# Part of the second-layernorm scale moved from GpSimd to VectorE, sequence slices 2 and 3 staged earlier, and expert-output gathers tracked per group of four tiles

A Trainium2 kernel in raw Bass, reviewed for correctness before it was run.

## The reference

~~~python
import numpy as np
import jax
import jax.numpy as jnp
def _softmax(x, axis=-1):
    return jax.nn.softmax(x, axis=axis)
def _gelu(x):
    return jax.nn.gelu(x, approximate=True)
def _silu(x):
    return jax.nn.silu(x)
def _sigmoid(x):
    return jax.nn.sigmoid(x)
def _layernorm(x, axis=-1, eps=1e-05):
    m = jnp.mean(x, axis=axis, keepdims=True)
    v = jnp.var(x, axis=axis, keepdims=True)
    return (x - m) / jnp.sqrt(v + eps)
def _scatter_add(tgt, idx, src, axis=0):
    return tgt.at[idx].add(src)
def _segment_sum(src, seg, n):
    return jax.ops.segment_sum(src, seg, n)
kernel_name = 'mk_seq_preln_d1_jaxref_r8_15c86d'
def setup_inputs(seed: int=0):
    np.random.seed(seed)
    _w = jnp.asarray
    def _L0_attn_setup():
        import jax, jax.numpy as jnp
        import numpy as np
        DIM = 128
        DIM_INNER = 192
        BATCH = 4
        SEQ = 512
        def log_g(x):
            return jnp.where(x >= 0, jnp.log(jax.nn.relu(x) + 0.5), -jax.nn.softplus(-x))
        def associative_scan_log(log_coeffs, log_values):
            a_star = jnp.cumsum(log_coeffs, axis=1)
            log_h0_plus_b = jax.lax.cumlogsumexp(log_values - a_star, axis=1)
            return a_star + log_h0_plus_b
        def _reference_tuple_inner(x, W_hg, b_hg, W_out, b_out, h0):
            seq_len = x.shape[1]
            hg = jnp.einsum('bsd,ed->bse', x, W_hg) + b_hg
            hidden, gate = jnp.split(hg, 2, axis=-1)
            log_coeffs = -jax.nn.softplus(gate)
            log_z = -jax.nn.softplus(-gate)
            log_values = log_z + log_g(hidden)
            prev_log_hidden = jnp.broadcast_to(log_g(h0)[None, None, :], (x.shape[0], 1, h0.shape[0]))
            log_values = jnp.concatenate([prev_log_hidden, log_values], axis=1)
            log_coeffs = jnp.pad(log_coeffs, ((0, 0), (1, 0), (0, 0)))
            log_out = associative_scan_log(log_coeffs, log_values)
            out = jnp.exp(log_out[:, -seq_len:])
            next_hidden = out[:, -1:]
            next_log_hidden = log_out[:, -1:]
            y = jnp.einsum('bsd,ed->bse', out, W_out) + b_out
            return (y, next_hidden, next_log_hidden)
        key = jax.random.key(seed)
        ks = jax.random.split(key, 6)
        s_in = 1.0 / np.sqrt(DIM)
        s_out = 1.0 / np.sqrt(DIM_INNER)
        return {'x': jax.random.normal(ks[0], (BATCH, SEQ, DIM), jnp.float32), 'W_hg': jax.random.normal(ks[1], (2 * DIM_INNER, DIM), jnp.float32) * s_in, 'b_hg': jnp.zeros((2 * DIM_INNER,), jnp.float32), 'W_out': jax.random.normal(ks[2], (DIM, DIM_INNER), jnp.float32) * s_out, 'b_out': jnp.zeros((DIM,), jnp.float32), 'h0': jax.random.normal(ks[3], (DIM_INNER,), jnp.float32)}
    _L0_attn_in = _L0_attn_setup()
    def _L0_ffn_setup():
        import jax, jax.numpy as jnp
        import numpy as np
        B, S, D, H, E, F, K = (2, 128, 128, 16, 8, 512, 2)
        EPS = 1e-05
        def _layernorm(x, g, b):
            mu = jnp.mean(x, axis=-1, keepdims=True)
            var = jnp.mean(jnp.square(x - mu), axis=-1, keepdims=True)
            return (x - mu) * jax.lax.rsqrt(var + EPS) * g + b
        key = jax.random.key(seed)
        ks = jax.random.split(key, 12)
        w = lambda k, shape: jax.random.normal(k, shape, dtype=jnp.float32) * 0.02
        return {'x': jax.random.normal(ks[0], (B, S, D), dtype=jnp.float32), 'ln1_g': jnp.ones((D,), jnp.float32), 'ln1_b': jnp.zeros((D,), jnp.float32), 'ln2_g': jnp.ones((D,), jnp.float32), 'ln2_b': jnp.zeros((D,), jnp.float32), 'Wq': w(ks[1], (D, D)), 'Wk': w(ks[2], (D, D)), 'Wv': w(ks[3], (D, D)), 'Wo': w(ks[4], (D, D)), 'Wg': w(ks[5], (D, E)), 'W1': w(ks[6], (E, D, F)), 'b1': jnp.zeros((E, F), jnp.float32), 'W2': w(ks[7], (E, F, D)), 'b2': jnp.zeros((E, D), jnp.float32)}
    _L0_ffn_in = _L0_ffn_setup()
    _d = {'L0_attn_x': _L0_attn_in['x'], 'L0_attn_W_hg': _L0_attn_in['W_hg'], 'L0_attn_b_hg': _L0_attn_in['b_hg'], 'L0_attn_W_out': _L0_attn_in['W_out'], 'L0_attn_b_out': _L0_attn_in['b_out'], 'L0_attn_h0': _L0_attn_in['h0'], 'L0_ffn_ln1_g': _L0_ffn_in['ln1_g'], 'L0_ffn_ln1_b': _L0_ffn_in['ln1_b'], 'L0_ffn_ln2_g': _L0_ffn_in['ln2_g'], 'L0_ffn_ln2_b': _L0_ffn_in['ln2_b'], 'L0_ffn_Wq': _L0_ffn_in['Wq'], 'L0_ffn_Wk': _L0_ffn_in['Wk'], 'L0_ffn_Wv': _L0_ffn_in['Wv'], 'L0_ffn_Wo': _L0_ffn_in['Wo'], 'L0_ffn_Wg': _L0_ffn_in['Wg'], 'L0_ffn_W1': _L0_ffn_in['W1'], 'L0_ffn_b1': _L0_ffn_in['b1'], 'L0_ffn_W2': _L0_ffn_in['W2'], 'L0_ffn_b2': _L0_ffn_in['b2']}
    _x0 = _d['L0_attn_x']
    _d['L0_attn_x'] = jax.random.normal(jax.random.fold_in(jax.random.key(seed), 1), (32, 256, 128), dtype=_x0.dtype)
    del _x0
    return _d
def reference(L0_attn_x, L0_attn_W_hg, L0_attn_b_hg, L0_attn_W_out, L0_attn_b_out, L0_attn_h0, L0_ffn_ln1_g, L0_ffn_ln1_b, L0_ffn_ln2_g, L0_ffn_ln2_b, L0_ffn_Wq, L0_ffn_Wk, L0_ffn_Wv, L0_ffn_Wo, L0_ffn_Wg, L0_ffn_W1, L0_ffn_b1, L0_ffn_W2, L0_ffn_b2):
    def _L0_attn_ref(x, W_hg, b_hg, W_out, b_out, h0):
        import jax, jax.numpy as jnp
        import numpy as np
        DIM = 128
        DIM_INNER = 192
        BATCH = 4
        SEQ = 512
        def log_g(x):
            return jnp.where(x >= 0, jnp.log(jax.nn.relu(x) + 0.5), -jax.nn.softplus(-x))
        def associative_scan_log(log_coeffs, log_values):
            a_star = jnp.cumsum(log_coeffs, axis=1)
            log_h0_plus_b = jax.lax.cumlogsumexp(log_values - a_star, axis=1)
            return a_star + log_h0_plus_b
        def _reference_tuple_inner(x, W_hg, b_hg, W_out, b_out, h0):
            seq_len = x.shape[1]
            hg = jnp.einsum('bsd,ed->bse', x, W_hg) + b_hg
            hidden, gate = jnp.split(hg, 2, axis=-1)
            log_coeffs = -jax.nn.softplus(gate)
            log_z = -jax.nn.softplus(-gate)
            log_values = log_z + log_g(hidden)
            prev_log_hidden = jnp.broadcast_to(log_g(h0)[None, None, :], (x.shape[0], 1, h0.shape[0]))
            log_values = jnp.concatenate([prev_log_hidden, log_values], axis=1)
            log_coeffs = jnp.pad(log_coeffs, ((0, 0), (1, 0), (0, 0)))
            log_out = associative_scan_log(log_coeffs, log_values)
            out = jnp.exp(log_out[:, -seq_len:])
            next_hidden = out[:, -1:]
            next_log_hidden = log_out[:, -1:]
            y = jnp.einsum('bsd,ed->bse', out, W_out) + b_out
            return (y, next_hidden, next_log_hidden)
        return _reference_tuple_inner(x, W_hg, b_hg, W_out, b_out, h0)[0]
    def _L0_ffn_ref(x, ln1_g, ln1_b, ln2_g, ln2_b, Wq, Wk, Wv, Wo, Wg, W1, b1, W2, b2):
        import jax, jax.numpy as jnp
        import numpy as np
        B, S, D, H, E, F, K = (2, 128, 128, 16, 8, 512, 2)
        EPS = 1e-05
        def _layernorm(x, g, b):
            mu = jnp.mean(x, axis=-1, keepdims=True)
            var = jnp.mean(jnp.square(x - mu), axis=-1, keepdims=True)
            return (x - mu) * jax.lax.rsqrt(var + EPS) * g + b
        Bb, Ss, Dd = x.shape
        Dh = Dd // H
        h = _layernorm(x, ln1_g, ln1_b)
        q = (h @ Wq).reshape(Bb, Ss, H, Dh)
        k = (h @ Wk).reshape(Bb, Ss, H, Dh)
        v = (h @ Wv).reshape(Bb, Ss, H, Dh)
        scores = jnp.einsum('bqhd,bkhd->bhqk', q, k) / jnp.sqrt(jnp.float32(Dh))
        attn = jax.nn.softmax(scores, axis=-1)
        ctx = jnp.einsum('bhqk,bkhd->bqhd', attn, v).reshape(Bb, Ss, Dd)
        x = x + ctx @ Wo
        m = _layernorm(x, ln2_g, ln2_b)
        xt = m.reshape(-1, Dd)
        T = xt.shape[0]
        probs = jax.nn.softmax(xt @ Wg, axis=-1)
        wts, idx = jax.lax.top_k(probs, K)
        wts = wts / jnp.sum(wts, axis=-1, keepdims=True)
        h1 = jax.nn.gelu(jnp.einsum('td,edf->etf', xt, W1) + b1[:, None, :])
        ye = jnp.einsum('etf,efd->etd', h1, W2) + b2[:, None, :]
        sel = ye[idx, jnp.arange(T)[:, None], :]
        moe_out = jnp.sum(wts[..., None] * sel, axis=1).reshape(Bb, Ss, Dd)
        return x + moe_out
    x = L0_attn_x
    x = x + _L0_attn_ref(_layernorm(x, axis=-1), L0_attn_W_hg, L0_attn_b_hg, L0_attn_W_out, L0_attn_b_out, L0_attn_h0)
    x = x + _L0_ffn_ref(_layernorm(x, axis=-1), L0_ffn_ln1_g, L0_ffn_ln1_b, L0_ffn_ln2_g, L0_ffn_ln2_b, L0_ffn_Wq, L0_ffn_Wk, L0_ffn_Wv, L0_ffn_Wo, L0_ffn_Wg, L0_ffn_W1, L0_ffn_b1, L0_ffn_W2, L0_ffn_b2)
    return x
_drawn_inputs = setup_inputs
def setup_inputs(seed=0):
    import zlib
    import numpy as np
    out = dict(_drawn_inputs(seed))
    spreads = {'L0_attn_b_hg': (0.0, 0.1),
     'L0_attn_b_out': (0.0, 0.1),
     'L0_ffn_ln1_g': (1.0, 0.6),
     'L0_ffn_ln1_b': (0.0, 0.8),
     'L0_ffn_ln2_g': (1.0, 0.6),
     'L0_ffn_ln2_b': (0.0, 0.8),
     'L0_ffn_b1': (0.0, 0.8),
     'L0_ffn_b2': (0.0, 0.28)}
    factors = {'L0_attn_h0': 3.165,
     'L0_ffn_Wq': 8.0,
     'L0_ffn_Wk': 8.0,
     'L0_ffn_Wv': 3.4,
     'L0_ffn_Wo': 3.972,
     'L0_ffn_W1': 3.478,
     'L0_ffn_W2': 3.185}
    for name, (base, spread) in spreads.items():
        noise = np.random.default_rng([zlib.crc32(name.encode()), seed]).standard_normal(out[name].shape)
        drawn = base * np.exp(spread * noise) if base else spread * noise
        out[name] = jnp.asarray(drawn.astype(out[name].dtype))
    for name, factor in factors.items():
        out[name] = (out[name] * factor).astype(out[name].dtype)
    return out
~~~

## The kernel before

This version passed the check below.

Parts that the change does not touch are left out, as marked.

~~~python
from contextlib import ExitStack
import numpy as np
import concourse.bass as bass
from concourse import mybir
ALU = mybir.AluOpType
ACT = mybir.ActivationFunctionType
AX = mybir.AxisListType
F32 = mybir.dt.float32
F16 = mybir.dt.float16
I32 = mybir.dt.int32
U32 = mybir.dt.uint32
P = 128
D = 128
NB, SL = 32, 256
T = NB * SL
NT = T // P
NG = NT // 4
DI = 192
HC = DI // 2
H, DH = 16, 8
NE, F = 8, 512
FC = F // P
BS = 256
# ... lines 24 to 29 left out
NBLK = BLK0[-1]
HN, HBLK = TILE0[1], BLK0[1]
EPS = 1e-5
MUL = 32.0
BIG = 3.0e38
C_ID = 0
C_MASK = C_ID + P
C_TRI = C_MASK + 5
C_KEY = C_TRI + P
C_END = C_KEY + NE
# ... lines 40 to 61 left out
def layer_kernel(nc, x, w_hg, b_hg, w_out, b_out, h0, g1, be1, g2, be2, wq, wk, wv, wo, wg, w1, b1,
# ... lines 63 to 65 left out
    xs = nc.dram_tensor("expert_in", (NBLK * BS, D), F32, kind="Internal").ap()
    ys = nc.dram_tensor("expert_out", (NBLK * BS, D), F32, kind="Internal").ap()
    ctx = ExitStack()
    with ctx:
        def sb(name, shape, dt=F32):
            return ctx.enter_context(nc.sbuf_tensor(name, shape, dt))
        def sem(name):
            return ctx.enter_context(nc.semaphore(name))
        bank = [ctx.enter_context(nc.psum_tensor(f"bank{k}", [P, 512], F32)) for k in range(8)]
        cst = sb("cst", [P, C_END])
        ident = cst[:, C_ID:C_ID + P]
        mask = [cst[:, C_MASK + j:C_MASK + j + 1] for j in range(5)]
        sel = sb("sel", [P, 5, 4, P], F16)
        blkn = sb("blkn", [1, NBLK])
        ones = sb("ones", [P, P])
        X = sb("X", [P, NT, D])
        HT = sb("HT", [P, T])
        MH = HT[:, :].rearrange("p (n d) -> p n d", d=D)
        Z = sb("Z", [P, NT, D])
        zflat = Z[:, :, :].rearrange("p n d -> p (n d)")
        mom = sb("mom", [P, 4, 6])
        ssum, sdif, sm2, sq = (sb(n, [P, 4]) for n in ("ssum", "sdif", "sm2", "sq"))
        mean, var, vare, rstd, var2, r12 = ([sb(f"{n}{s}", [P, 4]) for s in range(2)] for n in
                                            ("mean", "var", "vare", "rstd", "var2", "r12"))
        nmr = [sb(f"nmr{s}", [P, 4]) for s in range(2)]
        epsc = sb("epsc", [P, 4])
        mhalf = sb("mhalf", [P, 4])
        xh = [sb(f"xh{s}", [P, 4, D]) for s in range(2)]
        whg = sb("whg", [P, 4, HC])
        bhg = sb("bhg", [HC, 4])
        nbg = sb("nbg", [HC, 2])
        wout = sb("wout", [HC + 1, 2, D])
        h0s = sb("h0s", [HC, 2])
        h0g = sb("h0g", [HC, 2])
        h0t = sb("h0t", [HC, 2])
        aff = sb("aff", [P, 4])
        wqk = sb("wqk", [P, 2, D])
        wvo = sb("wvo", [P, 2, D])
        wgs = sb("wgs", [P, NE])
        b1s = sb("b1s", [P, NE * FC])
        b2s = sb("b2s", [P, NE, D])
        wst = [sb(f"wst{s}", [P, F]) for s in range(2)]
        w1h, w1l, w2h, w2l = (sb(n, [P, NE, F], F16) for n in ("w1h", "w1l", "w2h", "w2l"))
        KM = [sb(f"KM{s}", [P, 4, 4, SL], F16) for s in range(2)]
        VA = [sb(f"VA{s}", [P, 2, H, 32]) for s in range(2)]
        arena = sb("arena", [P, 6976])
        at = [0]
        def view(n, dt=F32):
            words = n if dt == F32 else n // 2
            v = arena[:, at[0]:at[0] + words]
            at[0] += words
            assert at[0] <= 6976
            return v if dt == F32 else v.bitcast(dt)
        def flat4(buf):
            return buf[:, :, :].rearrange("p a d -> p (a d)")
# ... lines 121 to 130 left out
        KA = view(1024, F16).rearrange("p (g t) -> p g t", g=4)
        QA = [v.rearrange("p (g t) -> p g t", g=4) for v in (view(1024, F16), flat4(xh[0]).bitcast(F16))]
        QM = [view(1024, F16).rearrange("p (g t) -> p g t", g=4) for _ in range(2)]
        nmax = view(2 * H).rearrange("p (t h) -> p t h", t=2)
        nmt = [view(SL, F16) for _ in range(2)]
        PT = [view(512) for _ in range(4)]
        CT = view(1024).rearrange("p (g t) -> p g t", g=4)
        rden = view(2 * H).rearrange("p (t h) -> p t h", t=2)
        CN = view(2 * D).rearrange("p (t d) -> p t d", t=2)
        CNT = view(SL)
        at[0] = 0
        MT = [view(512) for _ in range(2)]
        at[0] = 1024
        by_pair = [view(HN * NE) for _ in range(9)]
        by_token = [view(HN) for _ in range(9)]
        w_2, dif = by_token[5:7]
        tot, off, nblk, endb, cnti = (view(NE) for _ in range(5))
# ... lines 148 to 154 left out
        XB = [view(2 * D).rearrange("p (h d) -> p h d", h=2) for _ in range(4)]
# ... lines 156 to 159 left out
        GH = [view(FC * BS, F16) for _ in range(2)]
        GL = [view(FC * BS, F16) for _ in range(2)]
        YB = [view(2 * D).rearrange("p (h d) -> p h d", h=2) for _ in range(2)]
# ... lines 163 to 170 left out
        dve_own = sem("dve_own")
        pool_own = sem("pool_own")
        zero_ready = sem("zero_ready")
        rows_clear = sem("rows_clear")
        ones_ready = sem("ones_ready")
        row_ones = sem("row_ones")
        preset = sem("preset")
        norm1 = sem("norm1")
        rs1 = sem("rs1")
        xh1 = sem("xh1")
        tp1 = sem("tp1")
        xt_ready = sem("xt_ready")
        hg_done = sem("hg_done")
        act_gates = sem("act_gates")
        relu_done = sem("relu_done")
        g_ready = sem("g_ready")
        v_ready = sem("v_ready")
        scan_done = sem("scan_done")
        y_done = sem("y_done")
        x1_ready = sem("x1_ready")
        norm3 = sem("norm3")
        rs3 = sem("rs3")
        xh3 = sem("xh3")
        nmr_ready = sem("nmr_ready")
        z_ready = sem("z_ready")
        tp3 = sem("tp3")
        ht_ready = sem("ht_ready")
        htb_ready = sem("htb_ready")
        qk_done = sem("qk_done")
        v_done = sem("v_done")
        hi_ready = sem("hi_ready")
        lo_ready = sem("lo_ready")
        va_ready = sem("va_ready")
        selk_done = sem("selk_done")
        ka_ready = sem("ka_ready")
        km_ready = sem("km_ready")
        selq_done = sem("selq_done")
# ... lines 208 to 237 left out
        exp6 = sem("exp6")
        idx_ready = sem("idx_ready")
        tab_ready = sem("tab_ready")
        route_done = sem("route_done")
        scattered = [sem(f"scattered{k}") for k in range(2)]
        xb_in = [sem(f"xb_in{k}") for k in range(4)]
        tp7 = sem("tp7")
        xmh_ready = sem("xmh_ready")
        xml_ready = sem("xml_ready")
        up_done = sem("up_done")
        gelu_done = sem("gelu_done")
        gl_ready = sem("gl_ready")
        down_done = sem("down_done")
        yb_ready = sem("yb_ready")
        yb_out = [sem(f"yb_out{k}") for k in range(2)]
        gat_in = [sem(f"gat_in{k}") for k in range(1 + GRP0[2] - GRP0[1])]
        comb = sem("comb")
        o_out = [sem(f"o_out{k}") for k in range(2)]
        den_ready = sem("den_ready")
        xm_own = sem("xm_own")
        gh_own = sem("gh_own")
        cmb_own = sem("cmb_own")
        NPAR = 18
        def flat(ap):
            return ap.rearrange("p a d -> p (a d)")
        def tile(buf, n):
            return flat(buf[:, bass.ds(n, 1), :])
        def tiles(buf, i):
            return buf[:, bass.ds(4 * i, 4), :]
        def cols(buf, i, n):
            return buf[:, bass.ds(i * n, n)]
# ... lines 269 to 271 left out
        def two_by_two(eng, n, body, lo=0):
            for i in range(2 * (lo == 0)):
                body(i, i)
            with eng.Fori(max(lo // 2, 1), n // 2) as r:
                for s in range(2):
                    body(2 * r + s, s)
        def peeled(eng, n, body):
            body(1, 1)
            body(2, 0)
            with eng.Fori(1, (n - 2) // 2) as r:
                for s in range(2):
                    body(2 * r + 1 + s, 1 - s)
        def sequences(eng, first, body):
            last = SEQ0[1 if first == 0 else 2] - 1
            body(first, 0, tail=False)
            body(first + 1, 1)
            with eng.Fori(first // 2 + 1, last // 2) as r:
                for s in range(2):
                    body(2 * r + s, s)
            body(last - 1, 0, front=False)
            body(last, 1, front=False, nxt=False)
        def skewed(eng, n, first, second, lo=0):
            first(lo, 0)
            for i in range(2 * (lo == 0)):
                first(i + 1, 1 - i)
                second(i, i)
            with eng.Fori(max(lo // 2, 1), (n - 2) // 2) as r:
                for s in range(2):
                    first(2 * r + s + 1, 1 - s)
# ... lines 301 to 320 left out
        def _(sp):
# ... lines 322 to 345 left out
            par(b2s[:, :, :], b2.rearrange("(a e) d -> a e d", a=1).broadcast_to([P, NE, D]))
            with sp.Fori(1, NG // 2) as r:
                for s in range(2):
                    sp.wait_ge(x_in[s], 16 * r)
# ... lines 350 to 355 left out
            for k in range(2 * NE):
# ... lines 357 to 359 left out
                if k < NE:
                    sp.dma_start(wst[k % 2][:, :], w1[e]).then_inc(wst_in[k % 2], 16)
                else:
                    sp.dma_start(wst[k % 2][:, :].rearrange("p (c f) -> p c f", c=FC),
                                 w2[e].rearrange("(c f) d -> f c d", f=P)).then_inc(wst_in[k % 2], 16)
            def store_block(b, s):
                sp.wait_ge(yb_ready, b + 1)
                sp.dma_start(ys[bass.ds(b * BS, BS), :].rearrange("(h p) d -> p h d", p=P), YB[s])\
                  .then_inc(yb_out[s], 16)
            blocks(sp, 0, lambda b, q: store_block(b, q % 2))
            for i in range(NG):
                sp.wait_ge(comb, i + 1)
                sp.dma_start(out_tok[:, 4 * i:4 * i + 4, :], ob[i % 2]).then_inc(o_out[i % 2], 16)
            for s in range(2):
                sp.wait_ge(o_out[s], 16 * NG // 2)
        @block.gpsimd
        def _(pool):
            nc.gpsimd.memset(zero, 0.0).then_inc(zero_ready, 1)
            nc.gpsimd.memset(mhalf[:, :], -0.5).then_inc(preset, 1)
            nc.gpsimd.memset(epsc[:, :], EPS).then_inc(preset, 1)
            nc.gpsimd.memset(ones[:, :], 1.0).then_inc(ones_ready, 1)
            for s in range(2):
                nc.gpsimd.memset(VA[s][:, :, :, :], 0.0).then_inc(pool_own, 1)
            pool.wait_ge(pool_own, 2)
            for s in range(2):
                nc.gpsimd.memset(VA[s][:, :, :, DH:DH + 1], 1.0).then_inc(preset, 1)
            pool.wait_ge(preset, 4)
            def rsqrt(i, s, ready, done):
                pool.wait_ge(ready, i + 1)
                nc.gpsimd.tensor_tensor(rstd[s][:, :], vare[s][:, :], mhalf[:, :], ALU.pow).then_inc(done, 1)
            two_by_two(pool, NG, lambda i, s: rsqrt(i, s, norm1, rs1))
            def values_step(i, s):
                for u in range(2):
                    pool.wait_ge(g_ready, 2 * i + u + 1)
                    nc.gpsimd.tensor_tensor(zg[s][:, u, :], zg[s][:, u, :], hv[s][:, u, :], ALU.mult)\
                        .then_inc(v_ready, 1)
            two_by_two(pool, NG, values_step)
            def rsqrt_twice(i, s):
                used(pool, z_ready, i - 1)
                rsqrt(i, s, norm3, pool_own)
                k = 5 * i + 2
                pool.wait_ge(pool_own, k + 1)
                nc.gpsimd.tensor_tensor(var2[s][:, :], var[s][:, :], rstd[s][:, :], ALU.mult).then_inc(pool_own, 1)
                pool.wait_ge(pool_own, k + 2)
                nc.gpsimd.tensor_tensor(var2[s][:, :], var2[s][:, :], rstd[s][:, :], ALU.mult).then_inc(pool_own, 1)
                pool.wait_ge(pool_own, k + 3)
                nc.gpsimd.tensor_tensor(var2[s][:, :], var2[s][:, :], epsc[:, :], ALU.add).then_inc(pool_own, 1)
                pool.wait_ge(pool_own, k + 4)
                nc.gpsimd.tensor_tensor(r12[s][:, :], var2[s][:, :], mhalf[:, :], ALU.pow).then_inc(pool_own, 1)
                pool.wait_ge(pool_own, k + 5)
                nc.gpsimd.tensor_tensor(r12[s][:, :], r12[s][:, :], rstd[s][:, :], ALU.mult).then_inc(rs3, 1)
            two_by_two(pool, NG, rsqrt_twice)
            def slice_step(b, s):
                nc.gpsimd.tensor_copy(htb[s], cols(HT, b, SL)).then_inc(htb_ready, 1)
            pool.wait_ge(ht_ready, 1)
            pool.wait_ge(rows_clear, 16 * (NBLK * BS // 512))
            slice_step(0, 0)
            slice_step(1, 1)
            for k in range(2 * NE):
                whi, wlo = (w1h, w1l) if k < NE else (w2h, w2l)
                e, src = k % NE, wst[k % 2][:, :]
                pool.wait_ge(wst_in[k % 2], 16 * (k // 2 + 1))
                nc.gpsimd.tensor_copy(whi[:, e, :], src).then_inc(wsplit, 1)
                pool.wait_ge(wsplit, 2 * k + 1)
                nc.gpsimd.tensor_tensor(wlo[:, e, :], src, whi[:, e, :], ALU.subtract).then_inc(wsplit, 1)
            pool.wait_ge(ht_ready, NG)
            def next_slice(b, s):
                pool.wait_ge(v_done, b - 1)
                slice_step(b, s)
            with pool.Fori(1, SEQ0[1] // 2) as r:
                for s in range(2):
                    next_slice(2 * r + s, s)
            def norm5_step(i, s):
                rsqrt(i, s, norm5, rs5)
                nc.gpsimd.tensor_tensor(tiles(X, i), tiles(X, i), tiles(Z, i), ALU.add).then_inc(base_ready, 1)
            def scatter(n):
                for k in range(2):
                    pool.indirect_dma_start(xs, bass.IndirectOffsetOnAxis(idx[:, k, n:n + 1], 0),
                                            MH[:, n, :], None).then_inc(scattered[n // HN], 16)
            two_by_two(pool, GRP0[1], norm5_step)
            pool.wait_ge(lg_done, GRP0[1])
            next_slice(SEQ0[1], 0)
            next_slice(SEQ0[1] + 1, 1)
            pool.wait_ge(mh_ready, GRP0[1])
            pool.wait_ge(idx_ready, 1)
            for n in range(HN):
                scatter(n)
                b = SEQ0[1] + 2 + n // 4
                if n % 4 == 3 and b < NB:
                    next_slice(b, b % 2)
            two_by_two(pool, NG, norm5_step, lo=GRP0[1])
            pool.wait_ge(mh_ready, NG)
            pool.wait_ge(idx_ready, 2)
            for n in range(HN, NT):
                scatter(n)
            pool.wait_ge(base_ready, NG)
            pool.wait_ge(scattered[0], 32 * HN)
            pool.wait_ge(scattered[1], 32 * (NT - HN))
            for part in range(2):
                for s in range(2):
                    pool.wait_ge(yb_out[s], 8 * BLK0[part + 1])
                for n in range(TILE0[part], TILE0[part + 1]):
                    done = gat_in[1 + (n - HN) // 4 if part else 0]
                    for k in range(2):
                        pool.indirect_dma_start(gat[k][:, n, :], None, ys[0:BS * BLK0[part + 1], :],
                                                bass.IndirectOffsetOnAxis(idx[:, k, n:n + 1], 0))\
                            .then_inc(done, 16)
        @block.scalar
        def _(act):
            def copy(dst, src):
                return nc.scalar.activation(dst, src, ACT.Copy)
            def evac1(i, s):
                act.wait_ge(tp1, i + 1)
                copy(cols(HT, i, 512), bank[6 + s][:, :]).then_inc(xt_ready, 1)
            two_by_two(act, NG, evac1)
            act.wait_ge(bias_ready, 1)
            nc.scalar.activation(h0g[:, :], h0s[:, :], ACT.Sigmoid).then_inc(act_gates, 1)
            def gates(i, s):
                used(act, scan_done, 4 * (i - 1))
                for u in range(2):
                    act.wait_ge(hg_done, 2 * i + u + 1)
                    H_, G_ = bank[2 * u][0:HC, :], bank[2 * u + 1][0:HC, :]
# ... lines 482 to 485 left out
            gates(0, 0)
            peeled(act, NG, gates)
            gates(NG - 1, 1)
            def evac3(i, s):
                act.wait_ge(nmr_ready, i + 1)
                for t in range(4):
                    last = nc.scalar.activation(tile(Z, 4 * i + t), tile(X, 4 * i + t), ACT.Identity,
                                                bias=nmr[s][:, t:t + 1], scale=rstd[s][:, t:t + 1])
                last.then_inc(z_ready, 1)
                act.wait_ge(tp3, i + 1)
                nc.scalar.activation(cols(HT, i, 512), bank[6 + s][:, :], ACT.Identity,
                                     bias=aff[:, 1:2], scale=aff[:, 0:1]).then_inc(ht_ready, 1)
            two_by_two(act, NG, evac3)
            def front_hi(n, s):
                act.wait_ge(qk_done, n + 1)
# ... lines 501 to 585 left out
            def experts(b, q):
                if exists(b + 3):
                    x_hi(b + 3, (q + 3) % 4)
                if exists(b + 2):
                    gelu(b + 2, q % 2)
            act.wait_ge(scattered[0], 32 * HN)
            for q in range(4):
                load_block(q, q)
            blocks(act, -3, experts, second_part=lambda: act.wait_ge(scattered[1], 32 * (NT - HN)))
        @block.vector
        def _(dve):
            V = nc.vector
            count = [0]
            for s in range(2):
                V.memset(ot[s][HC:HC + 1, :, :], 1.0).then_inc(row_ones, 1)
            def moments(i, s, buf, base, done):
                k = base + 3 * i
                for t in range(4):
# ... lines 604 to 607 left out
                V.tensor_tensor(sdif[:, :], mom[:, :, 1], mom[:, :, 4], ALU.subtract)
                V.tensor_tensor(sm2[:, :], mom[:, :, 2], mom[:, :, 5], ALU.add).then_inc(dve_own, 1)
                dve.wait_ge(dve_own, k + 2)
                V.tensor_scalar(mean[s][:, :], ssum[:, :], 0.5, None, ALU.mult)
                V.scalar_tensor_tensor(sq[:, :], sdif[:, :], 0.25, sdif[:, :], ALU.mult, ALU.mult)
                V.tensor_scalar(sm2[:, :], sm2[:, :], 1.0 / D, None, ALU.mult).then_inc(dve_own, 1)
                dve.wait_ge(dve_own, k + 3)
                V.tensor_tensor(var[s][:, :], sm2[:, :], sq[:, :], ALU.add)
                V.scalar_tensor_tensor(vare[s][:, :], sm2[:, :], EPS, sq[:, :], ALU.add, ALU.add).then_inc(done, 1)
            def normed(i, s, buf, rs, done, dst=None, src=None):
                for t in range(4):
                    last = V.tensor_scalar(xh[s][:, t, :] if dst is None else tile(dst, 4 * i + t),
                                           tile(buf, 4 * i + t), mean[s][:, t:t + 1],
                                           (src or rstd)[s][:, t:t + 1], ALU.subtract, ALU.mult)
                if done is not None:
                    last.then_inc(done, 1)
            def moments1(i, s):
                dve.wait_ge(x_in[s], 8 * (i - s) + 16)
                moments(i, s, X, 0, norm1)
            def normed1(i, s):
                dve.wait_ge(rs1, i + 1)
                used(dve, tp1, i - 1)
                normed(i, s, X, rs1, xh1)
            skewed(dve, NG, moments1, normed1)
            dve.wait_ge(const_in, 16)
            dve.wait_ge(params_in, 16 * NPAR)
            V.tensor_scalar(nbg[:, :], bhg[:, 2:4], -1.0, None, ALU.mult)
            V.tensor_scalar(h0t[:, :], h0s[:, :], 0.0, None, ALU.max).then_inc(bias_ready, 1)
            own1 = 3 * NG
            dve.wait_ge(act_gates, 1)
            V.scalar_tensor_tensor(h0g[:, :], h0g[:, :], 0.5, h0t[:, :], ALU.min, ALU.add).then_inc(dve_own, 1)
            dve.wait_ge(dve_own, own1 + 1)
            def gates(i, s):
                for u in range(2):
                    dve.wait_ge(act_gates, 2 * i + u + 2)
                    V.tensor_scalar(hv[s][:, u, :], bank[2 * u][0:HC, :], bhg[:, u:u + 1], 0.0,
                                    ALU.add, ALU.max).then_inc(relu_done, 1)
                    dve.wait_ge(relu_done, 2 * i + u + 1)
                    V.scalar_tensor_tensor(hv[s][:, u, :], sh[s][:, u, :], 0.5, hv[s][:, u, :],
                                           ALU.min, ALU.add).then_inc(g_ready, 1)
            def scans(i, s):
                for u in range(2):
                    dve.wait_ge(v_ready, 2 * i + u + 1)
                    for b in range(2):
                        t = slice(SL * b, SL * b + SL)
                        V.tensor_tensor_scan(ot[s][0:HC, u, t], ag[s][:, u, t], zg[s][:, u, t],
                                             h0g[:, u:u + 1], ALU.mult, ALU.add).then_inc(scan_done, 1)
            def add_y(i, s):
                dve.wait_ge(y_done, i + 1)
                V.tensor_tensor(tiles(X, i), bank[4 + s][:, :].rearrange("p (n d) -> p n d", d=D),
                                tiles(X, i), ALU.add).then_inc(x1_ready, 1)
            def recurrence(i, s):
                gates(i, s)
                add_y(i - 1, 1 - s)
                scans(i, s)
            gates(0, 0)
            scans(0, 0)
            peeled(dve, NG, recurrence)
            recurrence(NG - 1, 1)
            add_y(NG - 1, 1)
            def moments3(i, s):
                dve.wait_ge(x1_ready, i + 1)
                moments(i, s, X, own1 + 1, norm3)
            def normed3(i, s):
                dve.wait_ge(rs3, i + 1)
                used(dve, tp3, i - 1)
                used(dve, z_ready, i - 1)
                V.scalar_tensor_tensor(nmr[s][:, :], mean[s][:, :], -1.0, rstd[s][:, :],
                                       ALU.mult, ALU.mult).then_inc(nmr_ready, 1)
                normed(i, s, X, rs3, xh3, src=r12)
            skewed(dve, NG, moments3, normed3)
            own3 = own1 + 1 + 3 * NG
            def front_lo(n, s):
                dve.wait_ge(hi_ready, n + 1)
                V.scalar_tensor_tensor(lo[s], hi[s], -1.0, bank[7][:, :], ALU.mult, ALU.add)\
                    .then_inc(lo_ready, 1)
            def front_v(n, s):
                dve.wait_ge(v_done, n + 1)
                used(dve, pv_done, 16 * (n - 1))
                V.tensor_copy(VA[s][:, :, :, 0:DH],
                              bank[6][:, 0:2 * D].rearrange("p (k h d) -> p k h d", k=2, d=DH))\
                    .then_inc(va_ready, 1)
            def front_mask(n, s):
                dve.wait_ge(ka_ready, 2 * n + 2)
                used(dve, st_done, 16 * (n - 1))
                for j in range(4):
                    last = V.tensor_scalar(KM[s][:, :, j, :], KA, mask[j], None, ALU.mult)
                last.then_inc(km_ready, 1)
            def max_chunk(n, c):
# ... lines 697 to 701 left out
                if c in (11, 15):
                    half, k = c // 15, H // 2 * (1 + c // 15)
                    dve.wait_ge(nmt_done, 2 * n + half + 1)
                    V.tensor_scalar(nmt[half][0:k, :], bank[6][0:k, 0:SL], 1.0 / MUL, None, ALU.mult)\
                        .then_inc(nmt_ready, 1)
            def tail_norm(m):
                for qt in range(2):
# ... lines 709 to 712 left out
                    V.tensor_tensor(CN[:, qt, :].rearrange("p (h d) -> p h d", d=DH), src[:, :, 0:DH],
                                    rden[:, qt, :, None].broadcast_to([P, H, DH]), ALU.mult)\
                        .then_inc(cn_ready, 1)
            def tail_copy(m):
                dve.wait_ge(cnt_done, m + 1)
                V.tensor_copy(CNT, bank[6][:, 0:SL]).then_inc(cnt_ready, 1)
            def tail_out(m):
                dve.wait_ge(wo_done, m + 1)
                z2 = Z[:, bass.ds(2 * m, 2), :]
                V.tensor_tensor(z2, bank[7][:, 0:2 * D].rearrange("p (n d) -> p n d", d=D), z2, ALU.add)\
                    .then_inc(x3_ready, 1)
            def attention(b, s, front=True, nxt=True, tail=True):
# ... lines 725 to 727 left out
                    max_chunk(n, 0)
                    max_chunk(n, 1)
                if tail:
                    tail_norm(b - 1)
                for c in range(2, 16):
                    if nxt:
                        max_chunk(n, c)
                    if tail and c == 3:
                        tail_copy(b - 1)
                    if tail and c == 4:
                        tail_out(b - 1)
                    if nxt and c == 4:
                        front_v(n, 1 - s)
                    if front and c == 6:
                        front_lo(b + 2, s)
            dve.wait_ge(preset, 4)
            dve.wait_ge(ht_ready, NG)
            def moments5(i, s):
                dve.wait_ge(x3_ready, 2 * i + 2)
                moments(i, s, Z, base5, norm5)
            def normed5(i, s):
                dve.wait_ge(rs5, i + 1)
                used(dve, tp5, i - 1)
                used(dve, mh_ready, i - 1)
                normed(i, s, Z, rs5, xh5)
            k = [own3]
            def step(ins):
                ins.then_inc(dve_own, 1)
                k[0] += 1
                dve.wait_ge(dve_own, k[0])
            def by_tile(v):
# ... lines 759 to 761 left out
            def route(part):
# ... lines 763 to 769 left out
                keys = cst[:, None, C_KEY:C_KEY + NE].broadcast_to([P, nt, NE])
                dve.wait_ge(lg_done, GRP0[part + 1])
                dve.wait_ge(ones_ready, 1)
                step(V.tensor_copy(lg, bank[0][:, NE * TILE0[part]:NE * TILE0[part + 1]]))
                for src, oh, m, r in ((lg, oh1, m1, r1), (l2, oh2, m2, r2)):
                    step(V.tensor_reduce(m, by_tile(src), AX.X, ALU.max))
                    step(V.tensor_tensor(by_tile(key), by_tile(src), over_e(m), ALU.is_equal))
                    step(V.tensor_tensor(by_tile(key), by_tile(key), keys, ALU.mult))
                    step(V.tensor_reduce(r, by_tile(key), AX.X, ALU.max))
                    step(V.tensor_tensor(by_tile(oh), by_tile(key), over_e(r), ALU.is_equal))
                    if src is lg:
                        step(V.scalar_tensor_tensor(l2, oh1, -BIG, lg, ALU.mult, ALU.add))
                V.tensor_tensor(dif, m2, m1, ALU.subtract).then_inc(dif_ready, 1)
                step(V.tensor_tensor(by_expert(ohs).rearrange("p e n -> p n e"), by_tile(oh1), by_tile(oh2), ALU.add))
                V.tensor_reduce(tot, by_expert(ohs), AX.X, ALU.add).then_inc(tot_ready, 1)
                step(V.tensor_tensor_scan(cum, ones[:, 0:1].broadcast_to([P, NE * nt]), ohs, 0.0, ALU.mult, ALU.add))
                step(V.tensor_tensor(cum, cum, ohs, ALU.subtract))
                dve.wait_ge(cnt_sum, part + 1)
                step(V.tensor_scalar(cntn[:, :], bank[1][:, 0:NE], float(BS - 1), None, ALU.add))
                step(V.tensor_scalar(cntn[:, :], cntn[:, :], BS.bit_length() - 1, None, ALU.logical_shift_right))
                step(V.tensor_copy(nblk, cntn[:, :]))
                step(V.tensor_tensor_scan(endb, ones[:, 0:NE], nblk, float(BLK0[part]), ALU.mult, ALU.add))
                step(V.tensor_tensor(off, endb, nblk, ALU.subtract))
                step(V.scalar_tensor_tensor(off, off, float(BS), bank[2][:, 0:NE], ALU.mult, ALU.add))
                step(V.tensor_tensor(off, off, by_expert(cum)[:, :, 0], ALU.subtract))
                step(V.tensor_tensor(by_expert(dst), by_expert(cum), off[:, :, None].broadcast_to([P, NE, nt]), ALU.add))
                for q, (oh, df) in enumerate(((oh1, d1f), (oh2, d2f))):
                    step(V.tensor_tensor(by_tile(prd), by_tile(oh), by_expert(dst).rearrange("p e n -> p n e"), ALU.mult))
# ... lines 798 to 804 left out
                dve.wait_ge(exp6, part + 1)
                step(V.tensor_scalar(w_1, w_2, 1.0, None, ALU.add))
                step(V.reciprocal(wts[:, 0, of_tiles], w_1))
                V.tensor_tensor(wts[:, 1, of_tiles], w_2, wts[:, 0, of_tiles], ALU.mult).then_inc(route_done, 1)
                for done in (idx_ready, tab_ready, route_done):
                    dve.wait_ge(done, part + 1)
            for part in range(2):
                first, last = SEQ0[part], SEQ0[part + 1] - 1
                for h in range(2):
                    V.memset(nmt[h], 0.0)
# ... lines 815 to 823 left out
                tail_out(last)
                base5 = k[0] - 3 * GRP0[part]
                skewed(dve, GRP0[part + 1], moments5, normed5, lo=GRP0[part])
                k[0] += 3 * (GRP0[part + 1] - GRP0[part])
                route(part)
            def x_lo(b, s):
                dve.wait_ge(xmh_ready, b + 1)
                used(dve, xml_ready, b)
                V.tensor_scalar(xm, bank[s][:, 0:BS], aff[:, 2:3], aff[:, 3:4], ALU.mult, ALU.add)\
                    .then_inc(xm_own, 1)
                dve.wait_ge(xm_own, b + 1)
# ... lines 835 to 841 left out
            def y_out(b, s):
                e = dve.value_load(blke[0:1, bass.ds(b, 1)], min_val=0, max_val=NE - 1)
                dve.wait_ge(down_done, b + 1)
                used(dve, yb_out[s], 8 * (b - s))
                V.tensor_tensor(YB[s], bank[6 + s][:, 0:2 * D].rearrange("p (h d) -> p h d", d=D),
                                b2s[:, bass.ds(e, 1), :].broadcast_to([P, 2, D]), ALU.add).then_inc(yb_ready, 1)
            def experts(b, q):
                if exists(b + 3):
                    x_lo(b + 3, (q + 1) % 2)
                if exists(b + 1):
                    split(b + 1, (q + 1) % 2)
                if exists(b - 1):
                    y_out(b - 1, (q + 1) % 2)
            blocks(dve, -3, experts)
            y_out(NBLK - 1, 1)
            dve.wait_ge(base_ready, NG)
            for i in range(NG):
                if i < GRP0[1]:
                    dve.wait_ge(gat_in[0], 32 * HN)
                else:
                    dve.wait_ge(gat_in[1 + i - GRP0[1]], 32 * 4)
                used(dve, comb, i)
                for t in range(4):
                    n = 4 * i + t
                    last = V.scalar_tensor_tensor(cmb[:, t, :], gat[0][:, n, :], wts[:, 0, n:n + 1],
                                                  X[:, n, :], ALU.mult, ALU.add)
                last.then_inc(cmb_own, 1)
                if i >= 2:
                    dve.wait_ge(o_out[i % 2], 16 * (i // 2))
                dve.wait_ge(cmb_own, i + 1)
                for t in range(4):
                    n = 4 * i + t
                    last = V.scalar_tensor_tensor(ob[i % 2][:, t, :], gat[1][:, n, :], wts[:, 1, n:n + 1],
                                                  cmb[:, t, :], ALU.mult, ALU.add)
                last.then_inc(comb, 1)
        @block.tensor
        def _(pe):
            def mm(dst, lhsT, rhs, start=True, stop=True):
                return nc.tensor.matmul(dst, lhsT, rhs, start=start, stop=stop)
            def transposes(bk, src, done):
                for t in range(4):
                    last = nc.tensor.transpose(bk[:, P * t:P * t + P], src[:, t, :], ident)
                last.then_inc(done, 1)
            pe.wait_ge(const_in, 16)
            def tp1_step(i, s):
                pe.wait_ge(xh1, i + 1)
                used(pe, xt_ready, i - 1)
                transposes(bank[6 + s], xh[s], tp1)
            two_by_two(pe, NG, tp1_step)
            pe.wait_ge(params_in, 16 * NPAR)
            pe.wait_ge(row_ones, 2)
# ... lines 893 to 899 left out
            def y_step(i, s):
# ... lines 901 to 907 left out
                last.then_inc(y_done, 1)
            skewed(pe, NG, hidden_gate, y_step)
            def tp3_step(i, s):
                pe.wait_ge(xh3, i + 1)
                used(pe, ht_ready, i - 1)
                transposes(bank[6 + s], xh[s], tp3)
            two_by_two(pe, NG, tp3_step)
            def banks_free(n):
                if n == 0:
                    pe.wait_ge(ht_ready, NG)
                elif n == SEQ0[1]:
                    pe.wait_ge(route_done, 1)
# ... lines 920 to 927 left out
            def proj_v(n, s, tail=False, second=False):
# ... lines 929 to 932 left out
                for kt in range(2):
                    last = mm(bank[6][:, P * kt:P * kt + P], htb[s][:, P * kt:P * kt + P], wvo[:, 0, :])
                last.then_inc(v_done, 1)
            def rows(n, parts, bk, half, done):
                for gi in range(2):
                    g = 2 * half + gi
                    for k, (sl, src) in enumerate(parts):
                        last = mm(bk[:, SL * gi:SL * gi + SL], sel[:, sl, g, :], src,
                                  start=k == 0, stop=k == len(parts) - 1)
                last.then_inc(done, 1)
            q_, k_ = slice(0, SL), slice(SL, 2 * SL)
            def sel_k(n, s):
# ... lines 945 to 1137 left out
def kernel(**inputs):
# ... lines 1139 to 1168 left out
    args = [nc.dram_tensor(k, v.shape, mybir.dt.from_np(v.dtype), kind="ExternalInput").ap()
            for k, v in arrays.items()]
    args.append(nc.dram_tensor("out", (NB, SL, D), F32, kind="ExternalOutput").ap())
# ... lines 1172 to 1174 left out
~~~

## The change

The scale for the two stacked layernorms is computed in closed form: VectorE forms `var*(1+EPS) + EPS*EPS` and GpSimd raises it to -0.5, replacing a chain of five dependent GpSimd steps after the first rsqrt. GpSimd also copies sequence slice 2 in the middle of the weight-split loop and slice 3 right after it, so the attention front need not wait for all the weights. The final combine waits for the gathers of its own four tiles instead of the whole first part. The `epsc` constant and its preset increment disappear.

~~~diff
--- before.py
+++ after.py
@@ -87,9 +87,8 @@
         ssum, sdif, sm2, sq = (sb(n, [P, 4]) for n in ("ssum", "sdif", "sm2", "sq"))
         mean, var, vare, rstd, var2, r12 = ([sb(f"{n}{s}", [P, 4]) for s in range(2)] for n in
                                             ("mean", "var", "vare", "rstd", "var2", "r12"))
         nmr = [sb(f"nmr{s}", [P, 4]) for s in range(2)]
-        epsc = sb("epsc", [P, 4])
         mhalf = sb("mhalf", [P, 4])
         xh = [sb(f"xh{s}", [P, 4, D]) for s in range(2)]
         whg = sb("whg", [P, 4, HC])
         bhg = sb("bhg", [HC, 4])
@@ -188,8 +187,9 @@
         scan_done = sem("scan_done")
         y_done = sem("y_done")
         x1_ready = sem("x1_ready")
         norm3 = sem("norm3")
+        var2_ready = sem("var2_ready")
         rs3 = sem("rs3")
         xh3 = sem("xh3")
         nmr_ready = sem("nmr_ready")
         z_ready = sem("z_ready")
@@ -249,9 +249,9 @@
         gl_ready = sem("gl_ready")
         down_done = sem("down_done")
         yb_ready = sem("yb_ready")
         yb_out = [sem(f"yb_out{k}") for k in range(2)]
-        gat_in = [sem(f"gat_in{k}") for k in range(1 + GRP0[2] - GRP0[1])]
+        gat_in = [sem(f"gat_in{k}") for k in range(NG)]
         comb = sem("comb")
         o_out = [sem(f"o_out{k}") for k in range(2)]
         den_ready = sem("den_ready")
         xm_own = sem("xm_own")
@@ -375,16 +375,15 @@
         @block.gpsimd
         def _(pool):
             nc.gpsimd.memset(zero, 0.0).then_inc(zero_ready, 1)
             nc.gpsimd.memset(mhalf[:, :], -0.5).then_inc(preset, 1)
-            nc.gpsimd.memset(epsc[:, :], EPS).then_inc(preset, 1)
             nc.gpsimd.memset(ones[:, :], 1.0).then_inc(ones_ready, 1)
             for s in range(2):
                 nc.gpsimd.memset(VA[s][:, :, :, :], 0.0).then_inc(pool_own, 1)
             pool.wait_ge(pool_own, 2)
             for s in range(2):
                 nc.gpsimd.memset(VA[s][:, :, :, DH:DH + 1], 1.0).then_inc(preset, 1)
-            pool.wait_ge(preset, 4)
+            pool.wait_ge(preset, 3)
             def rsqrt(i, s, ready, done):
                 pool.wait_ge(ready, i + 1)
                 nc.gpsimd.tensor_tensor(rstd[s][:, :], vare[s][:, :], mhalf[:, :], ALU.pow).then_inc(done, 1)
             two_by_two(pool, NG, lambda i, s: rsqrt(i, s, norm1, rs1))
@@ -395,39 +394,34 @@
                         .then_inc(v_ready, 1)
             two_by_two(pool, NG, values_step)
             def rsqrt_twice(i, s):
                 used(pool, z_ready, i - 1)
-                rsqrt(i, s, norm3, pool_own)
-                k = 5 * i + 2
-                pool.wait_ge(pool_own, k + 1)
-                nc.gpsimd.tensor_tensor(var2[s][:, :], var[s][:, :], rstd[s][:, :], ALU.mult).then_inc(pool_own, 1)
-                pool.wait_ge(pool_own, k + 2)
-                nc.gpsimd.tensor_tensor(var2[s][:, :], var2[s][:, :], rstd[s][:, :], ALU.mult).then_inc(pool_own, 1)
-                pool.wait_ge(pool_own, k + 3)
-                nc.gpsimd.tensor_tensor(var2[s][:, :], var2[s][:, :], epsc[:, :], ALU.add).then_inc(pool_own, 1)
-                pool.wait_ge(pool_own, k + 4)
-                nc.gpsimd.tensor_tensor(r12[s][:, :], var2[s][:, :], mhalf[:, :], ALU.pow).then_inc(pool_own, 1)
-                pool.wait_ge(pool_own, k + 5)
-                nc.gpsimd.tensor_tensor(r12[s][:, :], r12[s][:, :], rstd[s][:, :], ALU.mult).then_inc(rs3, 1)
+                rsqrt(i, s, norm3, rs3)
+                pool.wait_ge(var2_ready, i + 1)
+                nc.gpsimd.tensor_tensor(r12[s][:, :], var2[s][:, :], mhalf[:, :], ALU.pow).then_inc(rs3, 1)
             two_by_two(pool, NG, rsqrt_twice)
             def slice_step(b, s):
                 nc.gpsimd.tensor_copy(htb[s], cols(HT, b, SL)).then_inc(htb_ready, 1)
             pool.wait_ge(ht_ready, 1)
             pool.wait_ge(rows_clear, 16 * (NBLK * BS // 512))
             slice_step(0, 0)
             slice_step(1, 1)
+            def next_slice(b, s):
+                pool.wait_ge(v_done, b - 1)
+                slice_step(b, s)
             for k in range(2 * NE):
                 whi, wlo = (w1h, w1l) if k < NE else (w2h, w2l)
                 e, src = k % NE, wst[k % 2][:, :]
                 pool.wait_ge(wst_in[k % 2], 16 * (k // 2 + 1))
                 nc.gpsimd.tensor_copy(whi[:, e, :], src).then_inc(wsplit, 1)
                 pool.wait_ge(wsplit, 2 * k + 1)
                 nc.gpsimd.tensor_tensor(wlo[:, e, :], src, whi[:, e, :], ALU.subtract).then_inc(wsplit, 1)
+                if k == 4:
+                    pool.wait_ge(ht_ready, 2)
+                    next_slice(2, 0)
+            next_slice(3, 1)
             pool.wait_ge(ht_ready, NG)
-            def next_slice(b, s):
-                pool.wait_ge(v_done, b - 1)
-                slice_step(b, s)
-            with pool.Fori(1, SEQ0[1] // 2) as r:
+            with pool.Fori(2, SEQ0[1] // 2) as r:
                 for s in range(2):
                     next_slice(2 * r + s, s)
             def norm5_step(i, s):
                 rsqrt(i, s, norm5, rs5)
@@ -458,13 +452,12 @@
             for part in range(2):
                 for s in range(2):
                     pool.wait_ge(yb_out[s], 8 * BLK0[part + 1])
                 for n in range(TILE0[part], TILE0[part + 1]):
-                    done = gat_in[1 + (n - HN) // 4 if part else 0]
                     for k in range(2):
                         pool.indirect_dma_start(gat[k][:, n, :], None, ys[0:BS * BLK0[part + 1], :],
                                                 bass.IndirectOffsetOnAxis(idx[:, k, n:n + 1], 0))\
-                            .then_inc(done, 16)
+                            .then_inc(gat_in[n // 4], 16)
         @block.scalar
         def _(act):
             def copy(dst, src):
                 return nc.scalar.activation(dst, src, ACT.Copy)
@@ -667,10 +660,13 @@
             add_y(NG - 1, 1)
             def moments3(i, s):
                 dve.wait_ge(x1_ready, i + 1)
                 moments(i, s, X, own1 + 1, norm3)
+                dve.wait_ge(norm3, i + 1)
+                V.tensor_scalar(var2[s][:, :], var[s][:, :], 1.0 + EPS, EPS * EPS, ALU.mult, ALU.add)\
+                    .then_inc(var2_ready, 1)
             def normed3(i, s):
-                dve.wait_ge(rs3, i + 1)
+                dve.wait_ge(rs3, 2 * i + 2)
                 used(dve, tp3, i - 1)
                 used(dve, z_ready, i - 1)
                 V.scalar_tensor_tensor(nmr[s][:, :], mean[s][:, :], -1.0, rstd[s][:, :],
                                        ALU.mult, ALU.mult).then_inc(nmr_ready, 1)
@@ -739,9 +735,9 @@
                     if nxt and c == 4:
                         front_v(n, 1 - s)
                     if front and c == 6:
                         front_lo(b + 2, s)
-            dve.wait_ge(preset, 4)
+            dve.wait_ge(preset, 3)
             dve.wait_ge(ht_ready, NG)
             def moments5(i, s):
                 dve.wait_ge(x3_ready, 2 * i + 2)
                 moments(i, s, Z, base5, norm5)
@@ -855,12 +851,9 @@
             blocks(dve, -3, experts)
             y_out(NBLK - 1, 1)
             dve.wait_ge(base_ready, NG)
             for i in range(NG):
-                if i < GRP0[1]:
-                    dve.wait_ge(gat_in[0], 32 * HN)
-                else:
-                    dve.wait_ge(gat_in[1 + i - GRP0[1]], 32 * 4)
+                dve.wait_ge(gat_in[i], 32 * 4)
                 used(dve, comb, i)
                 for t in range(4):
                     n = 4 * i + t
                     last = V.scalar_tensor_tensor(cmb[:, t, :], gat[0][:, n, :], wts[:, 0, n:n + 1],
~~~

## The check

The check is the build for the chip, then a run in the instruction-level simulator with its race detector on. The run must end, and the outputs must be finite and agree with the reference within bounds. The ways it can end:

A. it passes
B. a data race: two accesses to the same memory (SBUF, PSUM or DRAM) that nothing orders, a PSUM bank conflict among them
C. a semaphore race: a wait that different increments can meet, or an increment or clear that is not ordered with a wait and can change what the wait sees
D. deadlock or hang: instructions wait on each other for ever, whether the build finds the cycle, the simulator stops, or the run times out
E. NaN or inf turns up in an output or on the way
F. wrong values: finite, but they differ from the reference by more than the check allows
G. a read of memory that was never written or still holds another tile's data, or an access out of bounds
H. the build refuses the kernel: no space, an operand or instruction that the hardware rules do not allow, or a check of the builder such as low-precision accumulation
I. the chip stops the program with an error

## The review, before the run

**Numerics of r12.** The old chain gave `(var*rstd^2 + EPS)^-0.5 * rstd` with `rstd = (var+EPS)^-0.5`. Multiplying out gives `(var + EPS*(var+EPS))^-0.5`, which is `(var*(1+EPS) + EPS^2)^-0.5`. The new `tensor_scalar` computes exactly that base. It stays positive, and fp32 represents `1.0 + EPS` adequately.

**var and var2.** `var[s]` is written just before the `vare` op that increments `norm3`. The new `dve.wait_ge(norm3, i + 1)` therefore orders the read, by the same in-order pattern that already covers `sq`. GpSimd reads `var2[s]` after `wait_ge(var2_ready, i + 1)`. For reuse, `skewed` runs `moments3(i)` after `normed3(i-2)`. That step waited for `rs3 >= 2(i-2)+2`, so the old `var2[s]` has been consumed. The new op leaves `dve_own` alone, so `own3 = own1 + 1 + 3 * NG` still holds.

**rs3.** There are now two increments per trip, first `rstd` and then `r12`, both from GpSimd in program order. VectorE waits for `2 * i + 2`, so both are complete. GpSimd may run one step ahead to 2i+3, but these are ordered increments from one engine, as with `wsplit` and `v_ready`. ScalarE reads `rstd` only after `nmr_ready`, which follows the `rs3` wait.

**rstd and r12 reuse.** `used(pool, z_ready, i - 1)` still protects `rstd[s]` from ScalarE's readers of trip i-2. GpSimd's write of `r12[s]` follows `var2_ready >= i+1`, which follows `normed3(i-2)` in VectorE order.

**Cycle in phase 3.** VectorE issues `moments3(i)` and `var2(i)` before waiting on `rs3` for trip i-1. GpSimd's `z_ready` wait is for trip i-2. No loop closes.

**preset and pool_own.** `preset` now receives mhalf plus two VA writes, which makes 3, and both visible waits say 3. `pool_own` reaches 2 and is waited at 2. Another `preset` wait at 4 in an omitted section would hang. VA's only visible non-GpSimd gate is on VectorE, and its readers should follow `va_ready`.

**Slices 2 and 3.** Each `ht_ready` increment covers 512 columns, so slices 2 and 3 lie in group 1 and `wait_ge(ht_ready, 2)` suffices. Reuse of `htb[0]` waits for `v_done >= 1` and `htb[1]` for `v_done >= 2`, the same values as before. The loop now starts at r=2, so slices 4 onwards follow once each. `htb_ready` still counts in slice order.

**Deadlock at k == 4.** This place deserves the least trust. GpSimd now stops the weight split until `v_done >= 1`. That needs `banks_free(0)`, hence `ht_ready` at NG, plus slice 0. All phase-3 GpSimd work was issued earlier, and slices 0 and 1 are already staged. SP may pause on `wst` reuse, but the parameter and x loads precede its weight loop and only expert and output stores follow it. Nothing visible that produces `v_done` consumes `wsplit`. Slice 3 still follows every weight split, so any later slice still implies finished weights.

**Fori bounds.** The scatter loop must stage every slice up to 31 from `SEQ0[1] + 2 + n // 4`, which forces `SEQ0[1] >= 20`. `Fori(2, SEQ0[1] // 2)` is therefore not empty.

**Gathers.** Each group has 4 tiles × 2 gathers × 16 = 128 increments on `gat_in[n // 4]`, and VectorE waits for `32 * 4`. That is the semaphore's full total, so no subset of DMAs can satisfy it. VectorE reads only tiles 4i..4i+3. The gather source ranges and the `yb_out`, `base_ready` and `scattered` waits are unchanged.

**Resources.** About 90 semaphore lines plus list extras give around 120 semaphores, against the 256 on the core, of which some are reserved. SBUF use falls slightly. The new VectorE op starts every operand at partition 0 and has valid immediates.

Chances: A 90%, B 2%, C 1.5%, D 3%, E 0.5%, F 1%, G 0.5%, H 1.2%, I 0.3%.

Forecast: A

## The result

The version passed the check.

## Which parts matter

Each of these was run through the same check:

- the change without its part at lines 671 to 862 (from `def normed3(i, s):`) of the kernel before: read memory that it had not written, or went out of bounds ("RuntimeError: Attempt to read data for sbuf tensor r120 (id: 28) accessed memory that's uninitialized")

## Why

The version passed the build and the simulated run with the race detector on. The code and one run with a part left out show why the riskiest places hold.

**rs3.** `rsqrt(i, s, norm3, rs3)` and the later `pow` into `r12[s]` each add 1, so a trip adds 2. After trip i the count is at least 2i+2, and `dve.wait_ge(rs3, 2 * i + 2)` needs exactly that. Both increments come from GpSimd in program order, so meeting the wait means `r12[s]` is written.

The run with a part left out bears on this. Without the part that starts at `def normed3(i, s):`, the wait is `rs3, i + 1` again. For i = 0 it asks for 1, and the `rstd` increment alone meets it. `normed` then reads `r12` too early, and the run stopped with "Attempt to read data for sbuf tensor r120 (id: 28) accessed memory that's uninitialized". That tensor is `r12[0]`, whose first reader is `normed3(0, 0)`.

The range begins at line 671, which the diff leaves unchanged and in front of which it inserts the `var2` lines of `moments3`, so those lines were most likely out too. Then nothing raised `var2_ready`, and GpSimd stopped before it could write `r12[0]`. Had they stayed, nothing would have ordered the read behind the write of `r12[0]`. Either way the old wait was met too soon.

**var and var2.** `var[s]` is written just before the op that increments `norm3`, and `dve.wait_ge(norm3, i + 1)` stands between it and the `var2` op. GpSimd reads `var2[s]` after `pool.wait_ge(var2_ready, i + 1)`. The slot is written again only after `normed3(i-2)`, which waited until the old `var2[s]` had been used. Dropping the `norm3` wait would leave the write and the read of `var[s]` on one engine with no semaphore and just the `vare` op between them. The Trainium skill's VectorE page measured stale reads on trn2 when the reader directly follows the writer; there one intervening op removed them, but it also says that AWS's compiler treats such a read as needing a semaphore. That slip was not run.

**The formula.** `(var + EPS*(var+EPS))` equals `var*(1+EPS) + EPS*EPS`, the scale and addend given to `tensor_scalar`. The passing comparison agrees with this.

**preset.** One `mhalf` write and two `VA` writes make 3, and both visible waits ask for 3. A wait left at 4 would never be met. This was not run to that point, because the reduced version stopped earlier.

**The stop inside the weight loop.** At `k == 4`, in code order, GpSimd has already staged slices 0 and 1 and finished all `rsqrt_twice` steps. `next_slice(2, 0)` waits for `v_done >= 1`, which slice 0 supplies. Slice 3 waits for 2, which slice 1 supplies. `wait_ge(ht_ready, 2)` covers columns up to 1024, the end of slice 3. The loop then starts at r = 2, so slices 4 onward are staged once each. Left at `Fori(1, ...)`, it would stage slices 2 and 3 twice and disturb the `htb_ready` count; not run.

**Gathers.** Four tiles with two gathers each give 8 × 16 = 128 on `gat_in[n // 4]`, and `32 * 4` is the full total. No subset of the gathers can meet the wait. The old wait `32 * HN` on `gat_in[0]` could not be met with 128 increments once HN exceeds 4; not run.

**What remains open.** The omitted lines of the tensor engine and `used` are not printed. That nothing hidden closes a cycle, or waits for a higher `preset`, rests on the pass alone. No run isolates the `k == 4` staging or the gather counts, and no speed is shown.

## On a chip

The pass covers the orderings that the simulator and its race detector model. It does not show that GpSimd's `pow` rounds the same on silicon or that the earlier staging and smaller gather groups save time, and nothing shown measures either. The `norm3` wait before `var` is read and the full-total gather waits follow what the skill pages ask for.

## The review in hindsight

The forecast was right. The deciding step was counting `rs3` at two increments per trip against `2 * i + 2`. The run with a part left out fails on `r12[0]`, the tensor which that wait protects. The review also closed `preset` at 3 and `gat_in` at 128, and it worked out why the GpSimd stop at `k == 4` closes no visible loop.

One figure is slightly low. It says "GpSimd may run one step ahead to 2i+3". VectorE issues `moments3(i+1)` and its `var2` before `normed3(i)` waits, so `norm3` and `var2_ready` both allow trip i+1 to finish, and `rs3` can stand at 2i+4. Trip i+2 is held back, since its `norm3` comes after `normed3(i)`. The conclusion stands because trip i+1 writes the other slot.

It put the least trust in the `k == 4` stop. No run tested that place alone.

## What to carry to other kernels

When a step that used to increment a semaphore once per trip starts to do so twice, recompute every wait on that semaphore. A wait left at the old count is met by the first of the two increments in the first trip, and earlier still in later trips, so it can admit a read of data not yet written. The reduced run, which most likely lacked the `var2` lines too, stopped at such a read of `r12[0]`. When DMAs are regrouped over several semaphores, check that each wait counts in full all the DMAs that can be in flight together on its own semaphore, because the Trainium skill's DMA page says an intermediate count does not tell which bytes have landed.
